# Pacing of the Pool engine's indirect row gathers in the two graph-convolution passes

A Trainium2 kernel in raw Bass, reviewed for correctness before it was run.

## The reference

~~~python
import numpy as np
import jax
import jax.numpy as jnp
def _softmax(x, axis=-1):
    return jax.nn.softmax(x, axis=axis)
def _gelu(x):
    return jax.nn.gelu(x, approximate=True)
def _silu(x):
    return jax.nn.silu(x)
def _sigmoid(x):
    return jax.nn.sigmoid(x)
def _layernorm(x, axis=-1, eps=1e-05):
    m = jnp.mean(x, axis=axis, keepdims=True)
    v = jnp.var(x, axis=axis, keepdims=True)
    return (x - m) / jnp.sqrt(v + eps)
def _scatter_add(tgt, idx, src, axis=0):
    return tgt.at[idx].add(src)
def _segment_sum(src, seg, n):
    return jax.ops.segment_sum(src, seg, n)
kernel_name = 'mk_gnn_ffn_d2_gnn_r8_d787f3'
def setup_inputs(seed: int=0):
    np.random.seed(seed)
    _w = jnp.asarray
    def _rec_inputs():
        import jax
        import jax.numpy as jnp
        _gk = jax.random.key(seed)
        x = -0.0003713 + 1 * jax.random.normal(jax.random.fold_in(_gk, 1), (6250, 256), jnp.float32)
        _s = jax.random.randint(jax.random.fold_in(_gk, 2), (50000,), 0, 6250, jnp.int32)
        _d = jax.random.randint(jax.random.fold_in(_gk, 3), (50000,), 0, 6250, jnp.int32)
        _loop = jnp.arange(6250, dtype=jnp.int32)
        src = jnp.concatenate([_s, _d, _loop])
        dst = jnp.concatenate([_d, _s, _loop])
        _o = jnp.argsort(dst, stable=True)
        src = src[_o]
        dst = dst[_o]
        edge_weight = -7.32377e-05 + 0.176746 * jax.random.normal(jax.random.fold_in(_gk, 12), (106250,), jnp.float32)
        return (x, src, dst, edge_weight)
    x, src, dst, edge_weight = _rec_inputs()
    def _L0_gnn_setup():
        import jax, jax.numpy as jnp
        import numpy as np
        N_NODES = 6250
        NNZ = 200000
        D_FEAT = 256
        key = jax.random.key(seed)
        k_x, k_v, k_r, k_c = jax.random.split(key, 4)
        x = jax.random.normal(k_x, (N_NODES, D_FEAT), dtype=jnp.float32)
        std = 1.0 / np.sqrt(NNZ / N_NODES)
        values = jax.random.normal(k_v, (NNZ,), dtype=jnp.float32) * std
        row = jax.random.randint(k_r, (NNZ,), 0, N_NODES, dtype=jnp.int64)
        col = jax.random.randint(k_c, (NNZ,), 0, N_NODES, dtype=jnp.int64)
        return {'x': x, 'values': values, 'row': row, 'col': col}
    _L0_gnn_all = _L0_gnn_setup()
    _L0_gnn_in = {k: v for k, v in _L0_gnn_all.items() if k in ()}
    del _L0_gnn_all
    def _L0_ffn_setup():
        import jax, jax.numpy as jnp
        import numpy as np
        TOP_K = 2
        LN_EPS = 1e-05
        key = jax.random.key(seed)
        ks = jax.random.split(key, 8)
        B, S, D, E, H = (16, 1024, 256, 8, 1024)
        x = jax.random.normal(ks[0], (B, S, D), dtype=jnp.float32)
        Wr = jax.random.normal(ks[1], (D, E), dtype=jnp.float32) * 0.1
        br = jnp.zeros((E,), dtype=jnp.float32)
        ln_g = jnp.ones((E, D), dtype=jnp.float32)
        ln_b = jnp.zeros((E, D), dtype=jnp.float32)
        W1 = jax.random.normal(ks[2], (E, D, H), dtype=jnp.float32) * (1.0 / np.sqrt(D))
        b1 = jnp.zeros((E, H), dtype=jnp.float32)
        W2 = jax.random.normal(ks[3], (E, H, D), dtype=jnp.float32) * (1.0 / np.sqrt(H))
        b2 = jnp.zeros((E, D), dtype=jnp.float32)
        return {'x': x, 'Wr': Wr, 'br': br, 'ln_g': ln_g, 'ln_b': ln_b, 'W1': W1, 'b1': b1, 'W2': W2, 'b2': b2}
    _L0_ffn_all = _L0_ffn_setup()
    _L0_ffn_in = {k: v for k, v in _L0_ffn_all.items() if k in ('Wr', 'br', 'ln_g', 'ln_b', 'W1', 'b1', 'W2', 'b2')}
    del _L0_ffn_all
    def _L1_gnn_setup():
        import jax, jax.numpy as jnp
        import numpy as np
        N = 6250
        E = 200000
        D = 256
        H = 256
        EPS = 1e-05
        def _gcn_conv(x, src, dst, W, b):
            ones = jnp.ones((src.shape[0],), x.dtype)
            deg_out = jnp.maximum(jax.ops.segment_sum(ones, src, num_segments=N), 1.0)
            deg_in = jnp.maximum(jax.ops.segment_sum(ones, dst, num_segments=N), 1.0)
            h = x * (deg_out ** (-0.5))[:, None]
            h = h @ W
            m = jax.ops.segment_sum(h[src], dst, num_segments=N)
            return m * (deg_in ** (-0.5))[:, None] + b
        def _layer_norm(h, gamma, beta):
            mu = jnp.mean(h, axis=-1, keepdims=True)
            var = jnp.mean(jnp.square(h - mu), axis=-1, keepdims=True)
            return (h - mu) * jax.lax.rsqrt(var + EPS) * gamma + beta
        key = jax.random.key(seed)
        ks = jax.random.split(key, 9)
        x = jax.random.normal(ks[0], (N, D), jnp.float32)
        src = jax.random.randint(ks[1], (E,), 0, N)
        dst = jax.random.randint(ks[2], (E,), 0, N)
        W1 = jax.random.normal(ks[3], (D, H), jnp.float32) / np.sqrt(D).astype(np.float32)
        b1 = jnp.zeros((H,), jnp.float32)
        W2 = jax.random.normal(ks[4], (H, H), jnp.float32) / np.sqrt(H).astype(np.float32)
        b2 = jnp.zeros((H,), jnp.float32)
        gamma = jnp.ones((H,), jnp.float32)
        beta = jnp.zeros((H,), jnp.float32)
        return {'x': x, 'W1': W1, 'b1': b1, 'W2': W2, 'b2': b2, 'gamma': gamma, 'beta': beta, 'src': src, 'dst': dst}
    _L1_gnn_all = _L1_gnn_setup()
    _L1_gnn_in = {k: v for k, v in _L1_gnn_all.items() if k in ('W1', 'b1', 'W2', 'b2', 'gamma', 'beta')}
    del _L1_gnn_all
    def _L1_ffn_setup():
        import jax, jax.numpy as jnp
        import numpy as np
        B, S, D = (8, 512, 256)
        H = 4 * D
        CAPACITY = 0.5
        key = jax.random.key(seed)
        ks = jax.random.split(key, 6)
        x = jax.random.normal(ks[0], (B, S, D), dtype=jnp.float32)
        attention_mask = jnp.zeros((B, 1, 1, S), dtype=jnp.float32)
        wr = jax.random.normal(ks[1], (D, 1), dtype=jnp.float32) * 0.02
        br = jnp.zeros((1,), dtype=jnp.float32)
        w1 = jax.random.normal(ks[2], (D, H), dtype=jnp.float32) * 0.02
        b1 = jnp.zeros((H,), dtype=jnp.float32)
        w2 = jax.random.normal(ks[3], (H, D), dtype=jnp.float32) * 0.02
        b2 = jnp.zeros((D,), dtype=jnp.float32)
        return {'x': x, 'attention_mask': attention_mask, 'wr': wr, 'br': br, 'w1': w1, 'b1': b1, 'w2': w2, 'b2': b2}
    _L1_ffn_all = _L1_ffn_setup()
    _L1_ffn_in = {k: v for k, v in _L1_ffn_all.items() if k in ('attention_mask', 'wr', 'br', 'w1', 'b1', 'w2', 'b2')}
    del _L1_ffn_all
    return {'x': x, 'src': src, 'dst': dst, 'edge_weight': edge_weight, 'L0_ffn_Wr': _L0_ffn_in['Wr'], 'L0_ffn_br': _L0_ffn_in['br'], 'L0_ffn_ln_g': _L0_ffn_in['ln_g'], 'L0_ffn_ln_b': _L0_ffn_in['ln_b'], 'L0_ffn_W1': _L0_ffn_in['W1'], 'L0_ffn_b1': _L0_ffn_in['b1'], 'L0_ffn_W2': _L0_ffn_in['W2'], 'L0_ffn_b2': _L0_ffn_in['b2'], 'L1_gnn_W1': _L1_gnn_in['W1'], 'L1_gnn_b1': _L1_gnn_in['b1'], 'L1_gnn_W2': _L1_gnn_in['W2'], 'L1_gnn_b2': _L1_gnn_in['b2'], 'L1_gnn_gamma': _L1_gnn_in['gamma'], 'L1_gnn_beta': _L1_gnn_in['beta'], 'L1_ffn_attention_mask': _L1_ffn_in['attention_mask'], 'L1_ffn_wr': _L1_ffn_in['wr'], 'L1_ffn_br': _L1_ffn_in['br'], 'L1_ffn_w1': _L1_ffn_in['w1'], 'L1_ffn_b1': _L1_ffn_in['b1'], 'L1_ffn_w2': _L1_ffn_in['w2'], 'L1_ffn_b2': _L1_ffn_in['b2']}
def reference(x, src, dst, edge_weight, L0_ffn_Wr, L0_ffn_br, L0_ffn_ln_g, L0_ffn_ln_b, L0_ffn_W1, L0_ffn_b1, L0_ffn_W2, L0_ffn_b2, L1_gnn_W1, L1_gnn_b1, L1_gnn_W2, L1_gnn_b2, L1_gnn_gamma, L1_gnn_beta, L1_ffn_attention_mask, L1_ffn_wr, L1_ffn_br, L1_ffn_w1, L1_ffn_b1, L1_ffn_w2, L1_ffn_b2):
    import jax
    import jax.numpy as jnp
    def _L0_gnn_ref(x, values, row, col):
        import jax, jax.numpy as jnp
        import numpy as np
        N_NODES = 6250
        NNZ = 200000
        D_FEAT = 256
        msgs = values[:, None] * x[col]
        out = jax.ops.segment_sum(msgs, row, num_segments=N_NODES)
        return out
    def _L0_ffn_ref(x, Wr, br, ln_g, ln_b, W1, b1, W2, b2):
        import jax, jax.numpy as jnp
        import numpy as np
        TOP_K = 2
        LN_EPS = 1e-05
        B, S, D = x.shape
        N = B * S
        xt = x.reshape(N, D)
        logits = xt @ Wr + br
        probs = jax.nn.softmax(logits, axis=-1)
        top_p, top_idx = jax.lax.top_k(probs, TOP_K)
        weights = top_p / top_p.sum(axis=-1, keepdims=True)
        mu = xt.mean(axis=-1, keepdims=True)
        var = ((xt - mu) ** 2).mean(axis=-1, keepdims=True)
        xn = (xt - mu) * jax.lax.rsqrt(var + LN_EPS)
        xe = xn[None, :, :] * ln_g[:, None, :] + ln_b[:, None, :]
        h = jax.nn.gelu(jnp.einsum('end,edh->enh', xe, W1) + b1[:, None, :], approximate=False)
        y = jnp.einsum('enh,ehd->end', h, W2) + b2[:, None, :]
        y_tok = jnp.transpose(y, (1, 0, 2))
        sel = jnp.take_along_axis(y_tok, top_idx[:, :, None], axis=1)
        out = (weights[:, :, None] * sel).sum(axis=1)
        return out.reshape(B, S, D)
    def _L1_gnn_ref(x, W1, b1, W2, b2, gamma, beta, src, dst):
        import jax, jax.numpy as jnp
        import numpy as np
        N = 6250
        E = 200000
        D = 256
        H = 256
        EPS = 1e-05
        def _gcn_conv(x, src, dst, W, b):
            ones = jnp.ones((src.shape[0],), x.dtype)
            deg_out = jnp.maximum(jax.ops.segment_sum(ones, src, num_segments=N), 1.0)
            deg_in = jnp.maximum(jax.ops.segment_sum(ones, dst, num_segments=N), 1.0)
            h = x * (deg_out ** (-0.5))[:, None]
            h = h @ W
            m = jax.ops.segment_sum(h[src], dst, num_segments=N)
            return m * (deg_in ** (-0.5))[:, None] + b
        def _layer_norm(h, gamma, beta):
            mu = jnp.mean(h, axis=-1, keepdims=True)
            var = jnp.mean(jnp.square(h - mu), axis=-1, keepdims=True)
            return (h - mu) * jax.lax.rsqrt(var + EPS) * gamma + beta
        h = _gcn_conv(x, src, dst, W1, b1)
        h = jax.nn.relu(h)
        h = _gcn_conv(h, src, dst, W2, b2)
        h = _layer_norm(h, gamma, beta)
        return h
    def _L1_ffn_ref(x, attention_mask, wr, br, w1, b1, w2, b2):
        import jax, jax.numpy as jnp
        import numpy as np
        B, S, D = (8, 512, 256)
        H = 4 * D
        CAPACITY = 0.5
        b, s, d = x.shape
        weights = (jnp.einsum('bsd,do->bso', x, wr) + br)[..., 0]
        k = max(1, int(CAPACITY * s))
        kk = k - 1 if k > 1 else 1
        _, idx = jax.lax.top_k(weights, k)
        sel_idx = idx[:, :kk]
        sel = jnp.take_along_axis(x, sel_idx[:, :, None], axis=1)
        h = jax.nn.gelu(jnp.einsum('bkd,dh->bkh', sel, w1) + b1)
        y = jnp.einsum('bkh,hd->bkd', h, w2) + b2
        w_sel = jnp.take_along_axis(weights, sel_idx, axis=1)
        y = y * w_sel[..., None]
        batch_idx = jnp.arange(b)[:, None]
        processed = jnp.zeros_like(x).at[batch_idx, sel_idx].set(y)
        return processed + x
    x = x + _L0_gnn_ref(_layernorm(x, axis=-1), edge_weight, src, dst)
    x = x + _L0_ffn_ref(_layernorm(x, axis=-1)[None], L0_ffn_Wr, L0_ffn_br, L0_ffn_ln_g, L0_ffn_ln_b, L0_ffn_W1, L0_ffn_b1, L0_ffn_W2, L0_ffn_b2)[0]
    x = x + _L1_gnn_ref(_layernorm(x, axis=-1), L1_gnn_W1, L1_gnn_b1, L1_gnn_W2, L1_gnn_b2, L1_gnn_gamma, L1_gnn_beta, src, dst)
    x = x + _L1_ffn_ref(_layernorm(x, axis=-1)[None], L1_ffn_attention_mask, L1_ffn_wr, L1_ffn_br, L1_ffn_w1, L1_ffn_b1, L1_ffn_w2, L1_ffn_b2)[0]
    return x
_drawn_inputs = setup_inputs
def setup_inputs(seed=0):
    import zlib
    import numpy as np
    out = dict(_drawn_inputs(seed))
    spreads = {'L0_ffn_br': (0.0, 0.1),
     'L0_ffn_ln_g': (1.0, 0.2),
     'L0_ffn_ln_b': (0.0, 0.1),
     'L0_ffn_b1': (0.0, 0.1),
     'L0_ffn_b2': (0.0, 0.1),
     'L1_gnn_b1': (0.0, 0.1),
     'L1_gnn_b2': (0.0, 0.1),
     'L1_gnn_gamma': (1.0, 0.2),
     'L1_gnn_beta': (0.0, 0.1),
     'L1_ffn_b1': (0.0, 0.8),
     'L1_ffn_b2': (0.0, 0.8)}
    factors = {'L1_ffn_wr': 4.29, 'L1_ffn_w1': 8.0, 'L1_ffn_w2': 8.0}
    for name, (base, spread) in spreads.items():
        noise = np.random.default_rng([zlib.crc32(name.encode()), seed]).standard_normal(out[name].shape)
        drawn = base * np.exp(spread * noise) if base else spread * noise
        out[name] = jnp.asarray(drawn.astype(out[name].dtype))
    for name, factor in factors.items():
        out[name] = (out[name] * factor).astype(out[name].dtype)
    return out
~~~

## The kernel before

This version passed the check below.

Parts that the change does not touch are left out, as marked.

~~~python
import itertools
from contextlib import ExitStack
import concourse.bass as bass
from concourse import mybir
P = 128
ALU = mybir.AluOpType
ACT = mybir.ActivationFunctionType
F32 = mybir.dt.float32
BF16 = mybir.dt.bfloat16
I32 = mybir.dt.int32
I16 = mybir.dt.int16
AX = mybir.AxisListType
FAR = 1.0e6
EPS = 1.0e-5
IN_RANGE = "computed on the chip from counts, within its range for any input"
class Chain:
    def __init__(self, engine, sem):
        self.engine, self.sem, self.n, self.loop, self.k = engine, sem, 0, None, 0
    def __call__(self, instruction):
        instruction.then_inc(self.sem, 1)
        if self.loop is None:
            self.n += 1
# ... lines 23 to 34 left out
def gnn_program(nc, x, src, dst, edge_weight, Wr, br, ln_g, ln_b, W1, b1, W2, b2,
                gW1, gb1, gW2, gb2, gamma, beta, fwr, fbr, fw1, fb1, fw2, fb2, out):
    N, D = x.shape
    E = src.shape[0]
    NE, H = W1.shape[0], W1.shape[2]
    T = -(-N // P)
    LAST = N - (T - 1) * P
    KC = D // P
    HC = H // P
    NBLK = -(-E // P)
    TAIL = E - (NBLK - 1) * P
    U = 16
    UM = UC = 24
    U2 = 20
    NI = -(-(NBLK + T - 1) // U) * U
    ROUNDS = NI // U
    assert U == 16
    NIT = -(-NI // P)
    NIP = NIT * P
    NB8 = NI // 8
    NB4 = -(-NBLK // 4)
    assert UM % 8 == 0 and UC % 4 == 0 and NI % 8 == 0
    W = D + 2
    EC = 7 * P
    EP = -(-E // EC)
    FULL, PART = E // EC, E % EC
    assert 96 < FULL < EP < P and PART > 0
    CUTS = [40, 80]
    ENDS_AT = [c * EC for c in CUTS] + [E]
    COUNT = [EC * c for c in CUTS] + [EC * EP]
    NBS = [CUTS[0] * 7, (CUTS[1] - CUTS[0]) * 7, NBLK - CUTS[1] * 7]
    BASES = [0, (NBS[0] + 1) * P, (NBS[0] + NBS[1] + 2) * P]
    LENGTHS = [ENDS_AT[0], ENDS_AT[1] - ENDS_AT[0], E - ENDS_AT[1]]
    MSGS = BASES[2] + (NBS[2] + 1) * P
    FIRST = [NBS[0], NBS[0] + NBS[1]]
    MIX = [(f // 8, -(-(f + T - 1) // 8)) for f in FIRST]
    assert all(f % 8 == 0 and 8 * (b - a) <= 56 for f, (a, b) in zip(FIRST, MIX)) and MIX[0][1] < MIX[1][0]
    QUADS = [-(-(n + 2 * T - 1) // 4) for n in NBS]
    NQ = sum(QUADS)
    NPR = 2 * NQ
    GROUPS = [-(-2 * q // P) for q in QUADS]
    CH = 7
    NCH = T // CH
    assert CH * NCH == T
    PP = 2 * P
    NT = 2 * ((2 * N - NE) // PP + NE)
    KSEL = max(1, N // 2) - 1
    PAIRS_ = -(-T // 2)
    FPAD = T * P + 2 * P
    with ExitStack() as ctx:
        def sb(name, shape, dt=F32):
            return ctx.enter_context(nc.sbuf_tensor(name, shape, dt))
        def sem(name):
            return ctx.enter_context(nc.semaphore(name))
        def dram(name, shape, dt=F32):
            return nc.dram_tensor(name, shape, dt).ap()
# ... lines 91 to 98 left out
        WORK = 6700
        SMALL = 2496
# ... lines 101 to 105 left out
        IOTA = sb("iota", [P, P])
        IDENT = sb("ident", [P, P])
        ONES = sb("ones", [P, P])
        TRI = sb("tri", [P, P])
        TRIB = sb("trib", [P, 3, P], BF16)
        PT = sb("param_t", [P, P])
        WRS = sb("wrs", [P, KC, NE])
        B2B = sb("b2_rows", [P, NE * D])
        BRB = sb("brb", [P, NE + 1])
# ... lines 115 to 118 left out
        XACC = XACCf.rearrange("p (t d) -> p t d", d=D + 1)
        X = XACC[:, :, 0:D]
        W1B = [reg_a[:, k * KC * H:(k + 1) * KC * H].rearrange("p (c h) -> p c h", c=KC) for k in range(2)]
        XNf = reg_b[:, 0:T * D]
        XN = XNf.rearrange("p (t d) -> p t d", d=D)
        ACCf = reg_b[:, 0:T * (D + 1)]
        ACC = ACCf.rearrange("p (t d) -> p t d", d=D + 1)
# ... lines 126 to 129 left out
        DG = ta[:, 0:NIP].rearrange("p (k n) -> p k n", n=P)
        RF = ta[:, NIP:NIP + NIT * 2 * P].rearrange("p (k a j) -> p k a j", k=NIT, a=2)
        CD = work[:, 0:NIP]
        DREL = tables[:, 0:NIP]
        WT = tables[:, NIP:2 * NIP]
        SRCI = tables[:, 2 * NIP:3 * NIP].bitcast(I32)
        SB = tables[:, 3 * NIP:4 * NIP]
        OUT_OF = tables[:, 4 * NIP:5 * NIP]
        WRW = tables[:, 4 * NIP:4 * NIP + KC * P].rearrange("p (c n) -> p c n", c=KC)
        CSP = tables[:, 5 * NIP:5 * NIP + NPR]
        RELQ = tables[:, 5 * NIP + NPR:5 * NIP + NPR + 32]
# ... lines 141 to 148 left out
        ROW_D, ROW_SA, ROW_SB = rows[0:1, 0:NIP], rows[0:1, NIP:NIP + NPR], rows[0:1, NIP + NPR:NIP + 2 * NPR]
        ROW_C, ROW_N, ROW_L = (rows[0:1, a_:a_ + n_] for a_, n_ in
                               ((NIP + 2 * NPR, NI), (NIP + 2 * NPR + NI, NI // 4), (NIP + 2 * NPR + NI + NI // 4, NB4)))
        at = NIP + 2 * NPR + NI + NI // 4 + NB4
        ROW_R, ROW_P = rows[0:1, NIP:2 * NIP], rows[0:1, at:at + T]
# ... lines 154 to 161 left out
        DSTR, SRCR, DSTF, HIB, CMPD, CMPS, PADM, PADR, MASKS, PICK, FIXS = carve(0, EC + 2, EC, EC + 2, EC, EC // 2, EC // 2, W,
                                                                           3 * P, 3 * (EC // 2), 52, 104)
        DSTR, SRCR, PADR = DSTR.bitcast(I32), SRCR.bitcast(I32), PADR.bitcast(I32)
        HID, HIS = (a_.bitcast(BF16) for a_ in (HIB[:, 0:EC // 2], HIB[:, EC // 2:EC]))
        CMPD, CMPS = CMPD.bitcast(BF16), CMPS.bitcast(BF16)
        MASKS = [CMPD] + [MASKS[:, k * (EC // 2):(k + 1) * (EC // 2)].bitcast(BF16) for k in range(3)]
        PICK = PICK.bitcast(BF16)
        CMPS2 = DSTR.bitcast(BF16)[:, 0:EC]
        OHR = 20
        OHP = ta[:, 0:OHR * P].rearrange("p (s n) -> p s n", n=P)
        DIST = ta[:, OHR * P:(OHR + 8) * P].rearrange("p (s n) -> p s n", n=P)
        assert T * (D + 1) + (OHR + 8) * P <= NE * KC * H and OHR % 4 == 0 and NI % 4 == 0
        G, BOH8 = carve(0, UM * W, 2 * 246)
        G = G.rearrange("p (u w) -> p u w", w=W)
        GCf = work[:, 0:UC * (D + 1)]
        GC = GCf.rearrange("p (u w) -> p u w", w=D + 1)
        GC2 = work[:, 0:U2 * D].rearrange("p (u w) -> p u w", w=D)
# ... lines 179 to 182 left out
        BOHP = [BOH8[:, k * 246:(k + 1) * 246].bitcast(BF16)[:, 0:10 * T].rearrange("p (j t) -> p j t", t=T) for k in range(2)]
        BOH8 = [b_[:, 1:10, :] for b_ in BOHP]
        OHT = ta[:, 0:8 * P].rearrange("p (s n) -> p s n", n=P)
        ROWB = ta[:, 8 * P:16 * P].bitcast(BF16).rearrange("p (k n) -> p k n", k=2)
        RANKS = ta[:, 16 * P:16 * P + 8 * T].rearrange("p (j t) -> p j t", t=T)
        RD = ta[:, 24 * P:24 * P + NIT * P // 2].bitcast(BF16).rearrange("p (k j) -> p k j", j=P)
        MIXT = tables[:, 5 * NIP + NPR + 32:5 * NIP + NPR + 32 + 8 * T].rearrange("p (j t) -> p j t", t=T)
        at = 5 * NIP + NPR + 32 + 8 * T
        PAIRS = tables[:, at:at + 246].bitcast(BF16)[:, 0:10 * T].rearrange("p (j t) -> p j t", t=T)
        FOURS = [tables[:, at + 246 + k * 196:at + 246 + (k + 1) * 196].bitcast(BF16).rearrange("p (j t) -> p j t", t=T)
# ... lines 193 to 195 left out
        QW = 4 * W
        CMPB = reg_b[:, T * D + 3 * P:T * D + 3 * P + NIT * NB4].rearrange("p (k g) -> p k g", g=NB4)
        ENDS = reg_b[:, T * D + 3 * P + NIT * NB4:T * D + 3 * P + (NIT + 1) * NB4]
        at = T * D + 3 * P + (NIT + 1) * NB4
        BLKF, BLKT = reg_b[0:1, at:at + NIP], reg_b[0:1, at + NIP:at + 2 * NIP].bitcast(I32)
        assert at + 2 * NIP <= NE * HC * D
        SOHS = ta[:, 16 * P + 8 * T:24 * P + 8 * T].rearrange("p (k s n) -> p k s n", k=2, n=P)
        SOHA = work[:, 0:8 * P].rearrange("p (k s n) -> p k s n", k=2, n=P)
        DISTA = work[:, 8 * P:16 * P].rearrange("p (k s n) -> p k s n", k=2, n=P)
        SROW = ta[:, 8 * P:8 * P + NIT * P].bitcast(I32).rearrange("p (k j) -> p k j", j=P)
        SROWF = ta[:, 0:NIT * P].rearrange("p (k j) -> p k j", j=P)
        BSRC = tables[:, 3 * NIP:4 * NIP].bitcast(I32)
        DGQ = reg_b[:, T * D:T * D + 3 * P].rearrange("p (k n) -> p k n", n=P)
        QG = [reg_b[:, T * D + k * QW:T * D + (k + 1) * QW] for k in range(3)] + [B2B[:, 0:QW]]
        QG += [work[:, 16 * P + k * QW:16 * P + (k + 1) * QW] for k in range(4)]
        assert 16 * P + 4 * QW <= WORK
        QG = [q_.rearrange("p (b w) -> p b w", w=W) for q_ in QG]
        assert T * D + 3 * QW <= NE * HC * D and QW <= NE * D
        XR, XT, ZB = carve(0, 2 * CH * D, 2 * D, 2 * D)
        XR = XR.rearrange("p (s t d) -> p s t d", s=2, d=D)
        XT = XT.rearrange("p (s c n) -> p s c n", s=2, c=KC)
        ZB = ZB.rearrange("p (s d) -> p s d", s=2)
        TE = T * NE
        LG, PR, EQ, OHB, TOT, INC, TI = carve(0, TE, TE, TE, 2 * TE, 2 * TE, 2 * TE, 4 * T)
        A_OH = work[:, 0:8 * P]
        at = 9 * TE + 4 * T
        B_OH, C_OH = work[:, at:at + 16 * NT], work[:, at + 16 * NT:at + 24 * NT]
        assert 8 * P <= 3 * TE and at + 24 * NT <= WORK
        C_OH = C_OH.rearrange("p (s n) -> p s n", s=8)
        A_OH = A_OH.rearrange("p (s n) -> p s n", s=8)
        B_OH = B_OH.rearrange("p (s n) -> p s n", s=8)
        IDT = INC[:, TE:TE + T]
        GT = INC[:, TE + T:TE + 3 * T].rearrange("p (s t) -> p s t", s=2)
        PR3, EQ3, LG3 = (a_.rearrange("p (t e) -> p t e", e=NE) for a_ in (PR, EQ, LG))
        OH1, OH2 = (OHB[:, k * TE:(k + 1) * TE].rearrange("p (t e) -> p t e", e=NE) for k in range(2))
        EXC, PA = TOT[:, 0:TE], TOT[:, TE:2 * TE].rearrange("p (t e) -> p t e", e=NE)
        HILO = TI[:, 0:4 * T].rearrange("p (h s t) -> p h s t", h=2, s=2)
        TII = EQ[:, 0:4 * T].bitcast(I32).rearrange("p (h s t) -> p h s t", h=2, s=2)
        HTB, GX, XE, YO, HS = carve(0, HC * PP, 2 * D, KC * PP, 4 * D, D)
        HT = [h_.rearrange("p (c n) -> p c n", c=HC) for h_ in (HTB, tables[:, 4096:4096 + HC * PP])]
        GX = GX.rearrange("p (h d) -> p h d", h=2)
        XE = XE.rearrange("p (c n) -> p c n", c=KC)
        YO = YO.rearrange("p (b h d) -> p b h d", b=2, h=2)
# ... lines 239 to 244 left out
        FBR = BRB[:, NE:NE + 1]
# ... lines 246 to 251 left out
        BOH = sm(26).bitcast(BF16)
        PIDX = sm(32).bitcast(I32)
        POS, JUNK = sm(8), sm(64)
        CNT = sm(104)
        START1, START2, BASE, DELTA1 = (sm(T + 1) for _ in range(4))
        TAIL_AT = 24 * P + NIT * P // 2
        START3, DELTA2 = (ta[:, TAIL_AT + k * (T + 1):TAIL_AT + (k + 1) * (T + 1)] for k in range(2))
        at = TAIL_AT + 2 * (T + 1)
        SEL = [ta[:, at + 56 * k:at + 56 * k + 8 * (MIX[k][1] - MIX[k][0])] for k in range(2)]
        STARTS, DELTA = [START1, START2, START3], [DELTA1, DELTA2]
        assert 24 * P + 8 * T <= TAIL_AT and at + 112 <= NE * KC * H - T * (D + 1)
        J14 = sm(NIT)
        ZERO = sm(2 * NT)
        MV = sm(4 * T).rearrange("p (s t k) -> p s t k", s=2, k=2)
        MV6 = sm(2 * 6 * CH).rearrange("p (s t k) -> p s t k", s=2, k=6)
        SQ, RS, NB = (sm(2 * T).rearrange("p (s t) -> p s t", s=2) for _ in range(3))
# ... lines 268 to 270 left out
        SGN = sm(T - 1)
        J7 = sm(NIT)
        ST, STI, BLF, ENF, NB49, INCL, OFF, KK, DK, TJ = (sm(T + 1) for _ in range(10))
        BSEL, KSL, ATB, ATK, ATC = (sm(NIT) for _ in range(5))
        BLKI = sm(NIT).bitcast(I32)
        STI = STI.bitcast(I32)
        VAL = sm(T)
        WV = sm(T)
        HITS = EQ[:, 0:7 * T].rearrange("p (k t) -> p k t", t=T)
        RM, PK = sm(T), sm(2 * T).rearrange("p (s t) -> p s t", s=2)
        DESC, TOFF, TLN, PB = (sm(NE) for _ in range(4))
        TILER, LESS, PERM = START2[:, 0:T], ENF[:, 0:T], sm(T)
        NBT, BLS, KEY, BLKS = DO, DI, T1, KSL.bitcast(I32)
        COL3, TILEC, ATT = sm(4), sm(1), sm(NIT)
        TLI = sm(NE).bitcast(I32)
        SC = sm(24)
        CNTS = sm(7)
        BITS, SOME = CNT[:, 0:77].bitcast(I32).rearrange("p (r k) -> p r k", k=7), START1[:, 0:T]
        MINUS_G, MINUS_F = sm(1), sm(1)
        EDGE = sm(3).bitcast(I32)
        EF, EI = sm(5), sm(3).bitcast(I32)
        DISORDER = sm(1).bitcast(I32)
        assert taken[0] <= SMALL, taken[0]
        ps = [ctx.enter_context(nc.psum_tensor(f"bank{k}", [P, 512], F32)) for k in range(8)]
        sems = {}
        def z(name):
            if name not in sems:
                sems[name] = ctx.enter_context(nc.semaphore(name))
# ... lines 299 to 307 left out
        POOL_ = mybir.EngineType.Pool
        PE_, DVE_, SP_, ACT_ = (mybir.EngineType.PE, mybir.EngineType.DVE, mybir.EngineType.SP,
                                mybir.EngineType.Activation)
        block = ctx.enter_context(nc.Block())
        NORMS = dict(ln0=("a", 0), ln1=("a", 1), ln3=("a", 2))
# ... lines 313 to 323 left out
        B_ACT = 5
        LN_A, LN_B = 3, 5
        CONST = 8
        ROW_AT = (2, 3, 4, 5, 10, 11, 12, 17, 18, 19, 24, 25, 26, 28)
        SUM_AT = [b + 4 for a, b in MIX]
        RATE = [6, 6]
        def quads_by(n):
            return sum(min(QUADS[k], max(0, n + 1 - SUM_AT[k]) * RATE[k] // 2) for k in range(2))
        EARLY = quads_by(NB8 - 1)
# ... lines 333 to 363 left out
        PAR_IN = 7 * 16
        MOE_STEPS = NT // 2
        SEARCH = [(28, 3), (25, 3), (22, 3), (19, 3), (16, 3), (13, 3), (10, 3), (7, 3), (4, 3), (1, 3), (0, 1)]
        MOE = dict(tag="moe", tiles=NT, tiles_before=0, bias=4 * NE, gelu=ACT.Gelu, table=xn2_t, target=x2_t)
        assert (T - 1) * NE + P <= 512 and KC * P <= NIP
        TILES_BEFORE = dict(rt=0, c1=T, c2=2 * T)
        AHEAD = 3
        assert AHEAD < UC // 4
        def gathered(tag, g):
            each = [16 * min(4, NBLK - 4 * k) for k in range(NB4)]
            return sum(each[g % (UC // 4):g + 1:UC // 4])
        for_tiles = [(2 * j, min(2, T - 2 * j)) for j in range(PAIRS_)]
        READY = [NI if 2 * j + 2 > T - 1 else (2 * j + 2) * (NBLK + T - 1) // (T - 1) for j in range(PAIRS_)]
        assert T % 2 == 1 and NBLK + T - 1 <= NI
        LAST_J = PAIRS_ - 1
        DIT = GW1.rearrange("p c d -> p (c d)")[0:T, 0:P]
# ... lines 380 to 383 left out
        TAIL_J = next(j for j in range(PAIRS_) if READY[j] + AT_FTR > NI + 1)
        END = READY[LAST_J] + AT_NORM4 + 11
# ... lines 386 to 391 left out
        def source_rank(i):
            return RC2I[:, i // P, 1, i % P:i % P + 1]
        def gathered2(g):
            first = sum(16 * min(4, NBLK - 4 * k) for k in range(NB4) if k % (UC // 4) == g % (U2 // 4))
            return z(f"conv_in{g % (U2 // 4)}"), first + 64 * (g // (U2 // 4) + 1)
        def expert(engine, j):
            return nc.values_load_multi_w_load_instructions(
# ... lines 399 to 418 left out
        def _(sp):
# ... lines 420 to 513 left out
            def arrived(tag, k):
                sp.wait_ge(z(f"conv_in{k % (UC // 4)}"), gathered(tag, k))
                sp.sem_inc(z(f"{tag}_landed"), min(4, NBLK - 4 * k))
            def reloads():
# ... lines 518 to 520 left out
                    yield
            def relays(tag, side):
                for k in range(AHEAD):
                    arrived(tag, k)
                for k in range(NB4 - AHEAD):
                    if k < NB4 - UC // 4:
                        sp.wait_ge(z(f"{tag}_mm"), sp.value_load(ROW_L[:, k:k + 1], min_val=1, max_val=NI))
                        sp.sem_inc(z(f"{tag}_free"), 4)
                    arrived(tag, k + AHEAD)
                    if k % 4 == 3:
                        next(side, None)
            sp.dma_start(fw1s[:, :, :], fw1.rearrange("(c p) h -> p c h", p=P)).then_inc(z("fw_in"), 16)
            relays("p1", reloads())
            sp.wait_ge(z("conv_add"), NI)
            sp.dma_start(fw2a, fw2[0:HC5 * P, :].rearrange("(c p) d -> p c d", p=P)).then_inc(z("fw_in"), 16)
            sp.dma_start(fw2b, fw2[HC5 * P:H, :].rearrange("(c p) d -> p c d", p=P)).then_inc(z("fw_in"), 16)
            for c in range(NCH):
                sp.wait_ge(z("relu1"), (c + 1) * CH)
                sp.dma_start(nodes(conv2_t, c), XR[:, c % 2, :, :]).then_inc(z(f"rows_out{c % 2}"), 16)
            for r in range(0, T - 1, 2):
                v = table_offsets(SP_, ROW_P[:, r:r + 1], T - 2)
                sp.wait_ge(z("sum_set"), r + 1)
                sp.dma_start(out[bass.ds(v[0] * P, P), :], X[:, r, :]).then_inc(z("sum_out"), 16)
            sp.wait_ge(z("sum_set"), T)
            sp.dma_start(out[(T - 1) * P:N, :], X[0:LAST, T - 1, :]).then_inc(z("sum_out"), 16)
            sp.wait_ge(z("sum_out"), 16 * T)
            sp.wait_ge(z("par_in"), PAR_IN)
            sp.wait_ge(z("b2_in"), 16)
            for k in range(2):
                sp.wait_ge(z(f"net_added{k}"), 16 * (NT // 2))
        @block.gpsimd
        def _(pool):
            g = nc.gpsimd
            ok = dict(allow_small_or_imprecise_dtypes=True)
            g.iota(IOTA[:], [[1, P]], base=0, channel_multiplier=0, **ok).then_inc(z("const"), 1)
            g.iota(J7, [[P, NIT]], base=0, channel_multiplier=1, **ok).then_inc(z("const"), 1)
            g.iota(J14, [[2 * P, NIT]], base=0, channel_multiplier=2, **ok).then_inc(z("const"), 1)
            g.iota(PCOL, [[0, 1]], base=0, channel_multiplier=1, **ok).then_inc(z("const"), 1)
            g.memset(ONES[:], 1.0).then_inc(z("const"), 1)
            g.memset(IDENT[:], 0.0).then_inc(z("const"), 1)
            pool.wait_ge(z("const"), 6)
            g.affine_select(out=IDENT[:], in_=IDENT[:], compare_op=ALU.not_equal, fill=1.0, base=0,
                            pattern=[[1, P]], channel_multiplier=-1).then_inc(z("const"), 1)
            g.affine_select(out=TRI[:], in_=ONES[:], compare_op=ALU.is_gt, fill=0.0, base=0,
                            pattern=[[1, P]], channel_multiplier=-1).then_inc(z("const"), 1)
            pool.wait_ge(z("rec_in"), 9 * 16)
            pool.wait_ge(z("disorder_set"), 1)
            with pool.If(disorder(POOL_) > 0):
                pool.dma_start(raw.rearrange("b a j -> b (a j)"), rec.rearrange("b a j -> b (a j)")
                               ).then_inc(z("fix_in"), 16)
                pool.wait_ge(z("fix_in"), 16)
                with pool.Fori(0, NBLK) as b_:
                    pool.dma_start(EDGE[:, :], raw[bass.ds(b_, 1), :, :].rearrange("b a j -> j (b a)"),
                                   allow_slow_non_contiguous=True).then_inc(z("fix_in"), 16)
                    pool.wait_ge(z("fix_idx"), b_ + 1)
                    pool.sem_inc(z("turn"), 1)
                    for a_ in range(3):
                        pool.wait_ge(z("const"), CONST)
                        g.indirect_dma_start(rec.rearrange("b a (j o) -> (b a j) o", o=1),
                                             bass.IndirectOffsetOnAxis(ap=EI[:, 1:2], axis=0),
                                             EDGE[:, a_:a_ + 1], None, element_offset=a_ * P,
                                             bounds_check=(NBLK - 1) * 3 * P + P - 1, oob_is_err=False
                                             ).then_inc(z("fix_in"), 16)
                    pool.wait_ge(z("fix_in"), b_ * 64 + 80)
            pool.wait_ge(z("blocks_set"), 1)
            for k in range(NIT):
                g.indirect_dma_start(recs[:, k, :, :].rearrange("p a j -> p (a j)"), None,
                                     rec.rearrange("b a j -> b (a j)"),
                                     bass.IndirectOffsetOnAxis(ap=BLKI[:, k:k + 1], axis=0)
                                     ).then_inc(z("rec_out"), 16)
            pool.wait_ge(z("msg_pad"), 64)
            for i in range(NI):
                u = i % UM
                if i % 8 == 0:
                    pool.wait_ge(z("m_idx"), i // 8 + 1)
                    pool.wait_ge(z("m_src"), i // 8 + 1)
                pool.wait_ge(z("m_row"), i + 1)
                g.indirect_dma_start(msgs, bass.IndirectOffsetOnAxis(ap=PIDX[:, i % 32:i % 32 + 1], axis=0),
                                     G[:, u, :], None, bounds_check=BASES[2] + LENGTHS[2] - 1, oob_is_err=False
                                     ).then_inc(z(f"ring_dma{u // 4}"), 16)
            def network(tag, tiles, tiles_before, table, target, **_):
                pairs, before = tiles // 2, tiles_before // 2
                def gather(j):
                    if j:
                        pool.wait_ge(z("net_tr"), j + before)
                    for h in range(2):
                        g.indirect_dma_start(GX[:, h, :], None, table,
                                             bass.IndirectOffsetOnAxis(ap=gidx_t[:, 2 * j + h:2 * j + h + 1], axis=0)
                                             ).then_inc(z(f"net_in{h}"), 16)
                def scatter(j):
                    for h in range(2):
                        pool.wait_ge(z("net_out"), 2 * (j + before) + h + 1)
                        if j and h == 0:
                            for k in range(2):
                                pool.wait_ge(z(f"net_added{k}"), 16 * (j + before))
                        g.indirect_dma_start(target, bass.IndirectOffsetOnAxis(
                            ap=sidx_t[:, 2 * j + h:2 * j + h + 1], axis=0),
                            YO[:, j % 2, h, :], None, compute_op=ALU.add).then_inc(z(f"net_added{h}"), 16)
                pool.wait_ge(z("slots"), 1)
                for j in range(min(3, pairs)):
                    gather(j)
                for j in range(pairs):
                    if j + 3 < pairs:
                        gather(j + 3)
                    scatter(j)
            def gathers(tag, table):
                for b_ in range(NBLK):
                    u = b_ % UC
                    if b_ >= UC and b_ % 4 == 0:
                        pool.wait_ge(z(f"{tag}_free"), b_ - UC + 4)
                    g.indirect_dma_start(GC[:, u, 0:D], None, table,
                                         bass.IndirectOffsetOnAxis(ap=BSRC[:, b_:b_ + 1], axis=0)
                                         ).then_inc(z(f"conv_in{u // 4}"), 16)
            def gathers_by_rank(table):
                for i in range(NI):
                    u = i % U2
                    if i >= U2 and i % 4 == 0:
                        pool.wait_ge(z("p2_mm"), i - U2 + 4)
                    g.indirect_dma_start(GC2[:, u, :], None, table,
                                         bass.IndirectOffsetOnAxis(ap=source_rank(i), axis=0)
                                         ).then_inc(z(f"conv_in{u // 4}"), 16)
            pool.wait_ge(z("table_set"), 4)
            for k in range(NIT):
                for a_, index in enumerate((BLKI, BLKS)):
                    g.indirect_dma_start(RC2I[:, k, a_, :], None, rec.rearrange("b a j -> (b a) j"),
                                         bass.IndirectOffsetOnAxis(ap=index[:, k:k + 1], axis=0)
                                         ).then_inc(z("rec_out"), 16)
            pool.wait_ge(z("s_add"), NPR)
            pool.wait_ge(z("x1_out"), 16 * (NCH + 1))
            for k in range(2):
                pool.wait_ge(*rows_out(k, 0))
            network(**MOE)
            for k in range(2):
                pool.wait_ge(z(f"net_added{k}"), 16 * (NT // 2))
            pool.wait_ge(z("net_mm2"), NT)
            g.memset(ACCf, 0.0).then_inc(z("acc_zero"), 1)
            for k in range(2):
                pool.wait_ge(*rows_out(k, 1))
            pool.wait_ge(z("bsrc_set"), 1)
            gathers("p1", conv1_t)
            for k in range(2):
                pool.wait_ge(*rows_out(k, 2))
            pool.wait_ge(z("conv_add"), NI)
            gathers_by_rank(conv2_t)
        @block.scalar
        def _(act):
            a = nc.scalar
            astep = Chain(act, z("a_step"))
            def ln_std(tag, c, s=0, twice=False):
                act.wait_ge(*norms(tag, "var", c + 1))
                a.activation(SQ[:, s, c * CH:(c + 1) * CH], MV[:, s, c * CH:(c + 1) * CH, 1], ACT.Sqrt,
                             bias=EPSC2 if twice else EPSC, scale=1.0 + EPS if twice else 1.0
                             ).then_inc(norms(tag, "std")[0], 1)
            def ln_apply(tag, c, src, dst_, s=0, between=None):
                act.wait_ge(*norms(tag, "scale", c + 1))
                for i in range(CH):
                    t = c * CH + i
                    ins = a.activation(dst_(i), src(i), ACT.Identity, bias=NB[:, s, t:t + 1], scale=RS[:, s, t:t + 1])
                    if between is not None:
                        between(t)
                ins.then_inc(norms(tag, "norm")[0], 1)
            act.wait_ge(z("edges_f"), 1)
            act.wait_ge(z("small_set"), 1)
            for b in range(B_ACT, T):
                astep(a.activation(CMPS[0:EP, :], HIS[0:EP, :], ACT.Sign, bias=SGN[0:EP, b - 1:b], scale=-1.0,
                                   accum_out=CNT[0:EP, 52 + b:53 + b]))
            for chunks, stds in ((range(0, LN_A), range(0, LN_B)), (range(LN_A, NCH), range(LN_B, NCH))):
                for c in stds:
                    ln_std("ln0", c)
                for c in chunks:
                    ln_apply("ln0", c, lambda i: X[:, c * CH + i, :], lambda i: XN[:, c * CH + i, :])
            act.wait_ge(z("rec_used"), NIT)
            act.wait_ge(z("rec_in"), 9 * 16)
            act.wait_ge(z("msg_pad"), 64)
            for i in range(NI):
                u = i % UM
                act.wait_ge(z("m_mm"), i + 1)
                if i >= UM and i % 4 == 0:
                    act.wait_ge(z(f"ring_dma{u // 4}"), 64 * (i // UM))
                a.activation(G[:, u, 0:D], ps[i % 3][:, 0:D], ACT.Copy, scale=WT[:, i:i + 1]).then_inc(z("m_row"), 1)
            landed(act, NI)
            for q in range(EARLY, NQ):
                if by_act(q):
                    k, user = q // 2 % 2, hots_user(q)
                    act.wait_ge(z("s_rel"), q + 1)
                    for b_ in range(4):
                        ins = a.activation(DISTA[:, k, b_, :], IOTA[:], ACT.Abs, bias=relative(q)[:, b_:b_ + 1],
                                           scale=-1.0)
                    ins.then_inc(z("s_dist"), 1)
                    act.wait_ge(z("s_dist"), hots_made(q)[1])
                    if user is not None:
                        act.wait_ge(z("s_mm"), 4 * (user + 1))
                    a.activation(SOHA[:, k, :, :], DISTA[:, k, :, :], ACT.Relu, scale=-1.0, bias=ONES[:, 0:1]
                                 ).then_inc(z("s_oh_act"), 1)
            def inv_root(tag, y):
                act.wait_ge(z(f"{tag}_y"), 1)
                a.activation(SQ[:, 0, :], y, ACT.Sqrt).then_inc(z(f"{tag}_root"), 1)
            def scale_onehots(tag, tiles, steps):
                for n in range(steps):
                    t = n % T
                    act.wait_ge(z("inv_oh"), n + 1)
                    a.activation(B_OH[:, n % 8, 0:tiles], C_OH[:, n % 8, 0:tiles], ACT.Copy, scale=IDT[:, t:t + 1]
                                 ).then_inc(z("inv_scaled"), 1)
            def network(tag, tiles, tiles_before, bias, gelu, **_):
                pairs, before = tiles // 2, tiles_before // 2
                act.wait_ge(z("slots"), 1)
                for j in range(pairs):
                    e = expert(ACT_, j) if tag == "moe" else None
                    if j >= 2:
                        act.wait_ge(z("net_mm2"), 2 * (j - 1 + before))
                    for k in range(HC):
                        col = bias + k if e is None else e * HC + (bias + k)
                        act.wait_ge(z("net_mm1"), (j + before) * HC + k // 2 * 2 + 2)
                        a.activation(HT[j % 2][:, k, :], ps[1 + k // 2][:, k % 2 * PP:(k % 2 + 1) * PP], gelu,
                                     bias=PT[:, bass.ds(col, 1)]).then_inc(z("net_gelu"), 1)
            def evacuate(tag, t):
                act.wait_ge(z("tile_tr"), t + 1 + TILES_BEFORE[tag])
                if t >= 2:
                    act.wait_ge(z("tile_mm"), t - 1 + TILES_BEFORE[tag])
                a.copy(XT[:, t % 2, :, :].rearrange("p c n -> p (c n)"), ps[t % 2][:, 0:D]).then_inc(z("tile_xt"), 1)
            inv_root("do", DI)
            for c in range(NCH + 1):
                if c < NCH:
                    ln_std("ln1", c, 0, True)
                if c >= 1:
                    ln_apply("ln1", c - 1, lambda i: X[:, (c - 1) * CH + i, :], lambda i: ACC[:, (c - 1) * CH + i, 0:D], 0,
                             (lambda t: evacuate("rt", t - CH)) if c > 1 else None)
            act.wait_ge(z("ln1_y"), 1)
            a.activation(SQ[:, 1, :], MV[:, 0, :, 1], ACT.Sqrt, bias=EPSC).then_inc(z("ln1_root"), 1)
# ... lines 750 to 875 left out
        def _(v):
# ... lines 877 to 1017 left out
            with v.If(disorder(DVE_) > 0):
                fix = Chain(v, z("fix_step"))
                with v.Fori(0, NBLK) as b_:
                    fix.enter(b_, 0, 13)
                    v.wait_ge(z("fix_in"), b_ * 64 + 32)
                    v.wait_ge(z("fix_rank"), b_ * 2 + 1)
                    fix(v.tensor_scalar(EI[:, 0:1], EDGE[:, 0:1], 7, None, ALU.arith_shift_right))
                    fix(v.tensor_copy(EF[:, 0:1], EI[:, 0:1]))
                    v.tensor_scalar(BOH[:, 0:T], IOTA[:, 0:T], EF[:, 0:1], None, ALU.is_equal
                                    ).then_inc(z("fix_tile"), 1)
                    v.wait_ge(z("fix_rank"), b_ * 2 + 2)
                    fix(v.scalar_tensor_tensor(JUNK[:, 0:T], ps[5][:, 0:T], 1.0, BOH[:, 0:T], ALU.mult, ALU.mult,
                                                accum_out=EF[:, 1:2]))
# ... lines 1031 to 1034 left out
                    for k in range(2):
                        fix(v.tensor_scalar(EF[:, 3 + k:4 + k], EF[:, 1:2], float(ENDS_AT[k]), None, ALU.is_lt))
                    v.wait_ge(z("fix_count"), b_ + 1)
                    for k in range(2):
                        ins = v.tensor_scalar(FIXS[:, 52 * k:52 * (k + 1)], IOTA[:, 0:52], EF[:, 2:3], EF[:, 3 + k:4 + k],
# ... lines 1040 to 1101 left out
            HI = DG.rearrange("p k n -> p (k n)").bitcast(I32)
# ... lines 1103 to 1156 left out
            def pair_tables():
# ... lines 1158 to 1179 left out
                step(v.tensor_scalar(BLKT[:, 0:NI], BLKT[:, 0:NI], 16, None, ALU.arith_shift_right))
                step(v.scalar_tensor_tensor(BLKF[:, 0:NI], BLKT[:, 0:NI], -float(UC), BLKF[:, 0:NI], ALU.mult, ALU.add))
                step(v.tensor_scalar(ROW_C, BLKF[:, 0:NI], float(D + 1), None, ALU.mult))
                step(v.tensor_scalar(ENDS[:, 0:P], IOTA[:], 4.0, 3.0, ALU.mult, ALU.add))
# ... lines 1184 to 1342 left out
            def network(tag, tiles, tiles_before, **_):
# ... lines 1344 to 1357 left out
                def result(j, e):
                    b_ = B2B[:, bass.ds(e * D, D)] if experts else FB2B
                    for h in range(2):
                        n = 2 * (j + before) + h
                        v.wait_ge(z("net_mm2"), n + 1)
                        if j >= 2:
                            v.wait_ge(z(f"net_added{h}"), 16 * (j - 1 + before))
                        v.tensor_tensor(YO[:, j % 2, h, :], ps[5 + n % 3][:, 0:D], b_, ALU.add).then_inc(z("net_y"), 1)
                        v.wait_ge(z("net_y"), n + 1)
                        v.tensor_scalar(YO[:, j % 2, h, :], YO[:, j % 2, h, :], gate_t[:, 2 * j + h:2 * j + h + 1], None,
# ... lines 1368 to 1631 left out
            ROUND = [0]
# ... lines 1633 to 1639 left out
            THR, SIGN, KTH, NEED = (SC[:, k:k + 1] for k in range(2, 6))
            CAND, KEEP = SC[:, 6:13], SC[:, 13:20]
# ... lines 1642 to 1680 left out
        def _(pe):
# ... lines 1682 to 1719 left out
            with pe.If(disorder(PE_) > 0):
                pe.matmul(ps[5][:, 0:T], ONES[0:1, :], ST[0:1, 0:T], start=True, stop=False, skip_group_check=True
                          ).then_inc(z("fix_rank"), 1)
                with pe.Fori(0, NBLK) as b_:
                    pe.wait_ge(z("fix_tile"), b_ + 1)
                    pe.matmul(ps[5][:, 0:T], TRIB[:, 0, :], BOH[:, 0:T], start=False, stop=False,
                              skip_group_check=True).then_inc(z("fix_rank"), 1)
                    pe.wait_ge(z("fix_src"), b_ + 1)
                    pe.matmul(ps[6][:, 0:104], ONES[:], FIXS, start=False, stop=False, skip_group_check=True
                              ).then_inc(z("fix_count"), 1)
                    pe.wait_ge(z("fix_idx"), b_ + 1)
                    pe.matmul(ps[5][:, 0:T], TRIB[:, 1, :], BOH[:, 0:T], start=False, stop=False,
                              skip_group_check=True).then_inc(z("fix_rank"), 1)
# ... lines 1733 to 1765 left out
            def sorted_sum(q):
                pe.wait_ge(*hots_made(q))
                pe.wait_ge(*landings(q))
                for pr in (2 * q, 2 * q + 1):
# ... lines 1770 to 1772 left out
                    for k in range(2):
                        b_ = 2 * (pr % 2) + k
                        pe.matmul(ps[sum_bank(pr)][:, 0:D + 1], hots(q)[:, b_, :], QG[landing(q)][:, b_, 0:D + 1],
                                  start=(k == 0), stop=(k == 1)).then_inc(z("s_mm"), 1)
            ranks(0)
# ... lines 1778 to 1880 left out
            def item_products(tag):
                pe.wait_ge(z("conv_one"), 1)
                def places(i):
                    return (pe.value_load(ROW_N[:, i // 4:i // 4 + 1], min_val=1, max_val=NBLK),
                            table_offsets(PE_, ROW_C[:, i:i + 4], (UC - 1) * (D + 1)))
                after = places(0)
                for i in range(NI):
# ... lines 1888 to 1996 left out
            for i in range(END):
# ... lines 1998 to 2017 left out
                if i < NI:
                    if i % 4 == 0:
                        pe.wait_ge(*gathered2(i // 4))
                        pe.wait_ge(z("conv_oh"), NI + i + 4)
                    if i >= 4:
# ... lines 2023 to 2038 left out
_INS = ['x', 'src', 'dst', 'edge_weight', 'L0_ffn_Wr', 'L0_ffn_br', 'L0_ffn_ln_g', 'L0_ffn_ln_b', 'L0_ffn_W1',
        'L0_ffn_b1', 'L0_ffn_W2', 'L0_ffn_b2', 'L1_gnn_W1', 'L1_gnn_b1', 'L1_gnn_W2', 'L1_gnn_b2', 'L1_gnn_gamma',
        'L1_gnn_beta', 'L1_ffn_wr', 'L1_ffn_br', 'L1_ffn_w1', 'L1_ffn_b1', 'L1_ffn_w2', 'L1_ffn_b2']
def kernel(**inputs):
# ... lines 2043 to 2048 left out
    for name in _INS:
        a = _np.ascontiguousarray(inputs[name])
        arrays[f"in_{name}_dram"] = a
        args.append(nc.dram_tensor(f"in_{name}_dram", a.shape, _mybir.dt.from_np(a.dtype), kind="ExternalInput").ap())
    shape = inputs["x"].shape
    args.append(nc.dram_tensor("out_0_dram", shape, _mybir.dt.from_np(_np.dtype("float32")),
# ... lines 2055 to 2059 left out
~~~

## The change

The two convolution passes fetch node rows from `conv1_t` and `conv2_t` with one indirect DMA per block in the first and one per item in the second, issued from Pool into the rings `GC` (24 slots) and `GC2` (20 slots). The change limits how far Pool runs ahead: before issuing gather n it waits until gather n-2 has landed, so at most two gathers are outstanding. The target is computed from the existing `conv_in` semaphores, using each gather's position in its group of four and its round of the ring. Ring recycling, consumers and addresses stay as they were.

~~~diff
--- before.py
+++ after.py
@@ -627,16 +627,22 @@
                 for b_ in range(NBLK):
                     u = b_ % UC
                     if b_ >= UC and b_ % 4 == 0:
                         pool.wait_ge(z(f"{tag}_free"), b_ - UC + 4)
+                    if b_ >= 2:
+                        k = b_ - 2
+                        pool.wait_ge(z(f"conv_in{k % UC // 4}"), 16 * (k // UC * 4 + k % 4 + 1))
                     g.indirect_dma_start(GC[:, u, 0:D], None, table,
                                          bass.IndirectOffsetOnAxis(ap=BSRC[:, b_:b_ + 1], axis=0)
                                          ).then_inc(z(f"conv_in{u // 4}"), 16)
             def gathers_by_rank(table):
                 for i in range(NI):
                     u = i % U2
                     if i >= U2 and i % 4 == 0:
                         pool.wait_ge(z("p2_mm"), i - U2 + 4)
+                    if i >= 2:
+                        k = i - 2
+                        pool.wait_ge(gathered2(k // 4)[0], gathered2(k // 4)[1] - 16 * (3 - k % 4))
                     g.indirect_dma_start(GC2[:, u, :], None, table,
                                          bass.IndirectOffsetOnAxis(ap=source_rank(i), axis=0)
                                          ).then_inc(z(f"conv_in{u // 4}"), 16)
             pool.wait_ge(z("table_set"), 4)
~~~

## The check

The check is the build for the chip, then a run in the instruction-level simulator with its race detector on. The run must end, and the outputs must be finite and agree with the reference within bounds. The ways it can end:

A. it passes
B. a data race: two accesses to the same memory (SBUF, PSUM or DRAM) that nothing orders, a PSUM bank conflict among them
C. a semaphore race: a wait that different increments can meet, or an increment or clear that is not ordered with a wait and can change what the wait sees
D. deadlock or hang: instructions wait on each other for ever, whether the build finds the cycle, the simulator stops, or the run times out
E. NaN or inf turns up in an output or on the way
F. wrong values: finite, but they differ from the reference by more than the check allows
G. a read of memory that was never written or still holds another tile's data, or an access out of bounds
H. the build refuses the kernel: no space, an operand or instruction that the hardware rules do not allow, or a check of the builder such as low-precision accumulation
I. the chip stops the program with an error

## The review, before the run

**Scope.** Only Pool's instruction stream changes. It gains one `wait_ge` per gather from the third onward, in `gathers` and in `gathers_by_rank`. No operand, shape, dtype or increment changes, so numerics, indices and uninitialised reads stand as in the passing version.

**Target arithmetic, first pass.** N=6250 gives T=49, and E=106250 gives NBLK=831 and NI=880. Gather k increments `conv_in{k % 24 // 4}` by 16. Through gather k, that semaphore has been given `k // 24` rounds of four plus `k % 4 + 1` gathers. The target `16 * (k // UC * 4 + k % 4 + 1)` is that total. It is reachable, since gathers 0..k are already issued.

**Target arithmetic, second pass.** `gathered2(k // 4)` names `conv_in{(k // 4) % 5}`, which equals `k % 20 // 4`. Its value is the first-pass total on that semaphore plus 64 per round. Subtracting `16 * (3 - k % 4)` gives the total through gather k. This is correct and reachable.

**Deadlock.** Pool waits only for DMAs it has already issued, and those need no further engine. The ring waits on `{tag}_free` and `p2_mm` still come first and are unchanged. No cycle appears.

**Buffers.** A `GC` slot is reused after `{tag}_free`, and a `GC2` slot after `p2_mm`. The new waits only delay issue, so no data race is added. The second pass starts after `conv_add` reaches NI, so first-pass increments are finished by then.

**Semaphore ownership: the doubtful place.** Four consecutive gathers share one `conv_in` semaphore. Every earlier wait shown on it takes the whole group. SP's `arrived` waits for `gathered(tag, k)`, which is 64 per full group. PE's `gathered2(i // 4)` ends at a multiple of four gathers. The next user of that semaphore is held back until the group has been consumed. A full-group target can therefore be met in one way only: all four gathers have landed.

The new waits stop inside a group. Trip by trip in the first pass:
- b_=0 and b_=1 issue gathers 0 and 1, both adding 16 to `conv_in0`, with nothing between them.
- b_=2 waits `conv_in0 >= 16`. Both gathers are in flight, with 32 increments due. Gather 0's sixteen, gather 1's sixteen, or eight of each all satisfy it.
- b_=3 waits `conv_in0 >= 32` with gathers 1 and 2 possibly in flight, and gather 0 not proven landed either. The target is again ambiguous.
- b_=4 waits `>= 48` while gather 3 may be adding to the same semaphore.
- b_=5 waits `>= 64`. Gather 4 is on `conv_in1`, so this one is exact.

Three waits in four are ambiguous. The second pass repeats the pattern: at i=2 it waits for the first-pass total plus 16 while its gathers 0 and 1 are both adding to `conv_in0`.

Issue order on the Pool queue does not repair this. The Trainium skill's page "DMA: Bandwidth & Descriptors" says a DMA's parts finish independently on up to 16 engines. It also says two in-flight DMAs sharing one semaphore can fill each other's count, and it prescribes one semaphore per in-flight slot.

The rest of the kernel avoids such ambiguous counts: `ring_dma{u // 4}` waits in multiples of 64, `net_added{h}` is split by half, and `rows_out{c % 2}` alternates. SP's relay into `{tag}_landed` exists to turn whole-group arrivals into a counter.

No data is consumed behind the new wait, so values would come out right. A detector that checks which increments can meet a wait does not depend on that, and should stop at the first-pass wait at b_=2.

**Least trust.** `pool.wait_ge(z(f"conv_in{k % UC // 4}"), 16 * (k // UC * 4 + k % 4 + 1))`, then its twin in `gathers_by_rank`. The version passes only if the simulator treats Pool-queue DMAs as completing in order.

Chances: A 0.14, B 0.02, C 0.79, D 0.02, E 0.00, F 0.01, G 0.01, H 0.01, I 0.00.

Forecast: C.

## The result

The version failed with a semaphore race.

~~~text
SemaphoreRace: Pool (I-14794) waits for semaphore $151 conv_in0 >= 16, which can be met by Pool (I-14788) (incremented it to 16) and also by Pool (I-14791) (incremented it to 32): on hardware the wait may pass after either.
~~~

## The repair

A later version passed the same check. Against the failing version:

~~~diff
--- before.py
+++ after.py
@@ -622,32 +622,31 @@
                 for j in range(pairs):
                     if j + 3 < pairs:
                         gather(j + 3)
                     scatter(j)
             def gathers(tag, table):
                 for b_ in range(NBLK):
                     u = b_ % UC
                     if b_ >= UC and b_ % 4 == 0:
                         pool.wait_ge(z(f"{tag}_free"), b_ - UC + 4)
-                    if b_ >= 2:
-                        k = b_ - 2
-                        pool.wait_ge(z(f"conv_in{k % UC // 4}"), 16 * (k // UC * 4 + k % 4 + 1))
+                    if b_:
+                        pool.wait_ge(z("paced"), b_)
+                    g.memset(JUNK[:, 0:16], 0.0).then_inc(z("paced"), 1)
                     g.indirect_dma_start(GC[:, u, 0:D], None, table,
                                          bass.IndirectOffsetOnAxis(ap=BSRC[:, b_:b_ + 1], axis=0)
                                          ).then_inc(z(f"conv_in{u // 4}"), 16)
             def gathers_by_rank(table):
                 for i in range(NI):
                     u = i % U2
                     if i >= U2 and i % 4 == 0:
                         pool.wait_ge(z("p2_mm"), i - U2 + 4)
-                    if i >= 2:
-                        k = i - 2
-                        pool.wait_ge(gathered2(k // 4)[0], gathered2(k // 4)[1] - 16 * (3 - k % 4))
+                    pool.wait_ge(z("paced"), NBLK + i)
+                    g.memset(JUNK[:, 0:16], 0.0).then_inc(z("paced"), 1)
                     g.indirect_dma_start(GC2[:, u, :], None, table,
                                          bass.IndirectOffsetOnAxis(ap=source_rank(i), axis=0)
                                          ).then_inc(z(f"conv_in{u // 4}"), 16)
             pool.wait_ge(z("table_set"), 4)
             for k in range(NIT):
                 for a_, index in enumerate((BLKI, BLKS)):
                     g.indirect_dma_start(RC2I[:, k, a_, :], None, rec.rearrange("b a j -> (b a) j"),
                                          bass.IndirectOffsetOnAxis(ap=index[:, k:k + 1], axis=0)
                                          ).then_inc(z("rec_out"), 16)
~~~

## Which parts matter

Each of these was run through the same check:

- only the part of the repair at lines 631 to 633 (from `if b_ >= 2:`) of the failing version: failed with a semaphore race, as before
- only the part of the repair at lines 642 to 644 (from `if i >= 2:`) of the failing version: failed with a semaphore race, as before

## Why

**The fault.** In `gathers` the change added this wait before each gather from the third onward:

`pool.wait_ge(z(f"conv_in{k % UC // 4}"), 16 * (k // UC * 4 + k % 4 + 1))`

Four consecutive gathers share one `conv_in` semaphore, because each ends in `.then_inc(z(f"conv_in{u // 4}"), 16)`. The new target counts the increments due through gather k. It does not say whose increments they are, and gather k+1 has already been issued when the wait runs.

**How the message comes about.** Gathers 0 and 1 go out with no wait between them, and both add 16 to `conv_in0`. At b_=2, k is 0, so Pool waits for `conv_in0 >= 16` while 32 increments are due.

The run took the semaphore to 16 with I-14788 and to 32 with I-14791. Nothing orders the two completions, so either can meet the wait of I-14794, and that is what the tool reports.

The target of 16 places the message in the first pass. When the second pass begins, `conv_in0` already stands at 35 groups of 64, which is 2240, so the lowest target there is 2256.

By the same count, the waits for k % 4 equal to 0, 1 and 2 stop inside a group while a later member may be in flight. The wait for k % 4 equal to 3 takes the full group and is exact. The tool printed only the first case.

**The second pass.** `gathered2(k // 4)[1] - 16 * (3 - k % 4)` is the same partial target on the same kind of shared semaphore. At i=2 it asks for 2256 while gathers 0 and 1 will bring the count to 2272.

**The repair.** It deletes both partial waits and paces with a new semaphore. Each trip runs `g.memset(JUNK[:, 0:16], 0.0).then_inc(z("paced"), 1)`, and the next trip waits for that count. Only one memset is outstanding at each wait, so each target has one possible source. The first pass makes NBLK = 831 increments, and the second starts at `NBLK + i`, so the count carries over.

**What the runs of parts decide.** With only the first-pass part replaced, the check still fails with a semaphore race, so the second-pass wait is a fault of its own. With only the second-pass part replaced it also fails, as the first-pass wait remains. Both deletions are needed.

The second part also cannot stand alone. Without the 831 first-pass increments, its first wait on `paced` could never be met. That run stopped at the race and shows nothing about this.

**Cure or silence.** The race is cured, since the two waits that stopped inside a shared group are gone. The limit of two outstanding gathers is not kept. Memset b_-1 stands after gather b_-2 in code, but it waits for no `conv_in` increment, so its completion does not show that gather b_-2 has landed.

The memset and `paced` lines are not what removes the race. The version before the change passed without any pacing, so deleting the two waits alone gives back a passing kernel. To keep a landing limit, a wait on the full target of an earlier group, as the k % 4 equal to 3 case already does, would be exact as long as no later group on the same semaphore has been issued (not run).

**Not settled.** The printed tool text covers only the first-pass wait. The version before the change passed the check without pacing; no run shows whether pacing helps on a chip, or how many gathers are in flight under either scheme.

## On a chip

The ambiguity is real on a chip: the Trainium skill's page "DMA: Bandwidth & Descriptors" says the up to 16 engines of a DMA finish independently, and that a later DMA on a shared semaphore can fill an earlier one's count. Here the early pass would only loosen the pacing. By the code shown, slot reuse is held by `{tag}_free` and `p2_mm` and the waits on arrived rows that are shown take whole groups, so wrong values are not expected; this was not run on a chip.

## The review in hindsight

The review was right, and it named the exact wait the tool stopped at: "b_=2 waits `conv_in0 >= 16`. Both gathers are in flight, with 32 increments due."

The deciding step was to stop asking whether the target was reachable, which it had already established, and to ask which increments could make it up. Writing the first trips out showed two gathers on `conv_in0` with a target equal to one of them. Comparing this with `gathered(tag, k)`, which asks for 64 per full group, showed why the older waits were safe and the new ones were not.

It also said the second pass repeats the pattern, which the run with only the first part repaired bears out. It kept the effect on data apart from the effect on the detector, and so chose the semaphore race over wrong values. The one condition it left open, that the simulator might treat Pool-queue DMAs as completing in order, is settled by the tool text: "on hardware the wait may pass after either."

## What to carry to other kernels

When a wait is added on a semaphore that several DMAs share, list every DMA on it that may be in flight at that point and compare the total due with the target. Where nothing orders their completions, a target below that total can be met by the wrong DMA, even if they are issued in order from one queue. Wait for the total due from every DMA that can be in flight on that semaphore, later rounds of a ring included, or give each in-flight DMA its own semaphore, or issue the later DMA only after a wait for the earlier ones, as `scatter` does with `net_added{h}`. A wait that guards no data is still checked, and each copy of the pattern has to be repaired.
